# A change to a kernel

A Trainium2 kernel in Tile for eight cores. Each change is traced through the code before it is run; then its result is given, and at the end why.

## The inputs

From the reference program:

~~~python
kernel_name = 'mk_seq_preln_d1_jaxref_r8_727b3c'
_drawn_inputs = setup_float32
def setup_float32(seed: int=0):
    np.random.seed(seed)
    _w = jnp.asarray
    def _L0_attn_setup():
        import jax, jax.numpy as jnp
        import numpy as np
        EMBED_DIM = 128
        NUM_HEADS = 16
        HEAD_DIM = EMBED_DIM // NUM_HEADS
        FEATURE_EPS = 1e-06
        DEN_EPS = 1e-06
        key = jax.random.key(0)
        k_x, k_qw, k_qb, k_ow, k_ob = jax.random.split(key, 5)
        b, l = (2, 256)
        x = jax.random.normal(k_x, (b, l, EMBED_DIM), dtype=jnp.float32)
        s = 1.0 / np.sqrt(EMBED_DIM)
        qkv_w = jax.random.uniform(k_qw, (3 * EMBED_DIM, EMBED_DIM), minval=-s, maxval=s, dtype=jnp.float32)
        qkv_b = jax.random.uniform(k_qb, (3 * EMBED_DIM,), minval=-s, maxval=s, dtype=jnp.float32)
        out_w = jax.random.uniform(k_ow, (EMBED_DIM, EMBED_DIM), minval=-s, maxval=s, dtype=jnp.float32)
        out_b = jax.random.uniform(k_ob, (EMBED_DIM,), minval=-s, maxval=s, dtype=jnp.float32)
        return {'x': x, 'qkv_w': qkv_w, 'qkv_b': qkv_b, 'out_w': out_w, 'out_b': out_b}
    _L0_attn_in = _L0_attn_setup()
    def _L0_ffn_setup():
        import jax, jax.numpy as jnp
        import numpy as np
        B, S, D, E, K = (4, 256, 128, 8, 2)
        H = 4 * D
        key = jax.random.key(0)
        k0, k1, k2, k3 = jax.random.split(key, 4)
        x = jax.random.normal(k0, (B, S, D), dtype=jnp.float32)
        router_w = jax.random.normal(k1, (E, D), dtype=jnp.float32) * 0.02
        w1 = jax.random.normal(k2, (E, H, D), dtype=jnp.float32) * 0.02
        w2 = jax.random.normal(k3, (E, D, H), dtype=jnp.float32) * 0.02
        return {'x': x, 'router_w': router_w, 'w1': w1, 'w2': w2}
    _L0_ffn_in = _L0_ffn_setup()
    _d = {'L0_attn_x': _L0_attn_in['x'], 'L0_attn_qkv_w': _L0_attn_in['qkv_w'], 'L0_attn_qkv_b': _L0_attn_in['qkv_b'], 'L0_attn_out_w': _L0_attn_in['out_w'], 'L0_attn_out_b': _L0_attn_in['out_b'], 'L0_ffn_router_w': _L0_ffn_in['router_w'], 'L0_ffn_w1': _L0_ffn_in['w1'], 'L0_ffn_w2': _L0_ffn_in['w2']}
    _x0 = _d['L0_attn_x']
    _d['L0_attn_x'] = jax.random.normal(jax.random.fold_in(jax.random.key(0), 1), (4, 512, 128), dtype=_x0.dtype)
    del _x0
    return _d
def setup_float32(seed=0):
    import zlib
    import numpy as np
    out = dict(_drawn_inputs(seed))
    spreads = {}
    factors = {'L0_ffn_router_w': 5.241, 'L0_ffn_w1': 4.622, 'L0_ffn_w2': 4.574}
    for name, (base, spread) in spreads.items():
        noise = np.random.default_rng([zlib.crc32(name.encode()), seed]).standard_normal(out[name].shape)
        drawn = base * np.exp(spread * noise) if base else spread * noise
        out[name] = jnp.asarray(drawn.astype(out[name].dtype))
    for name, factor in factors.items():
        out[name] = (out[name] * factor).astype(out[name].dtype)
    return out
def setup_inputs():
    return {k: jnp.asarray(v).astype(jnp.bfloat16) for k, v in setup_float32(0).items()}
~~~

## The kernel

This version passes the check below.

~~~python
import numpy as np
import ml_dtypes
from concourse import mybir, bass
from concourse.libnrt import (
    PhysicalAddress,
    get_dma_mask_from_physical,
    logical_to_physical_core_id,
    TRN2_NUM_CORES_PER_NODE as NODE,
)
from concourse.kernels.custom_comms.operand import DstId, remote_transfer
BF = mybir.dt.bfloat16
F32 = mybir.dt.float32
ALU = mybir.AluOpType
ACTF = mybir.ActivationFunctionType
GROUPS = [list(range(8))]
def input_shard_spec():
    return {
        "L0_attn_x": (("core_a", "core_b"), None, None),
        "L0_ffn_w1": (("core_a", "core_b", "hbm"), None, None),
        "L0_ffn_w2": (("core_a", "core_b", "hbm"), None, None),
    }
def _consts():
    p = np.arange(128)
    ident = np.eye(128, dtype=np.float32)
    neg = np.where(p[:, None] > p[None, :], -1e30, 0.0)
    keep = np.where(p[:, None] > p[None, :], 0.0, 1.0)
    blk = ((p // 8)[:, None, None] == np.arange(16)[None, :, None]).astype(np.float32)
    blk = np.repeat(blk, 9, axis=2).reshape(128, 144)
    both = np.concatenate([np.zeros_like(blk), blk], axis=1)
    c = np.concatenate([ident, neg, keep, both], axis=1)
    return c.astype(ml_dtypes.bfloat16)
def kernel(tc, ins, outs):
    nc = tc.nc
    x, qkv_w, qkv_b = ins["L0_attn_x"], ins["L0_attn_qkv_w"], ins["L0_attn_qkv_b"]
    out_w, out_b = ins["L0_attn_out_w"], ins["L0_attn_out_b"]
    rw, w1, w2 = ins["L0_ffn_router_w"], ins["L0_ffn_w1"], ins["L0_ffn_w2"]
    out = outs[0]
    ctab = nc.inline_tensor(_consts(), name="ctab")
    par_v = nc.vector.snap(nc.vector.partition_id() % 2)
    par_p = nc.gpsimd.snap(nc.gpsimd.partition_id() % 2)
    with (
        tc.sbuf_pool(name="sb", bufs=1) as sb,
        tc.sbuf_pool(name="rot", bufs=2) as rot,
        tc.sbuf_pool(name="hid", bufs=3) as hid,
        tc.psum_pool(name="ps", bufs=1) as psm,
        tc.manual_schedule(),
    ):
        def T(name, shape, dt=BF):
            return sb.tile(shape, dt, name=name)
        count = iter(range(1000))
        def P(bank, shape, dt=F32):
            return psm.tile(shape, dt, name=f"p{next(count)}", offset=int(2048 * bank))
        x_sb = T("x_sb", [128, 4, 128])
        cst = T("cst", [128, 672])
        w1n = T("w1n", [128, 4, 128])
        wqn = T("wqn", [128, 3, 128])
        won = T("won", [128, 128])
        w2n = T("w2n", [128, 512])
        bias = T("bias", [128, 512])
        rwn = T("rwn", [8, 128])
        biasq = T("biasq", [128, 544])
        wqm = T("wqm", [128, 544])
        epsk = T("epsk", [128, 128])
        ones = T("ones", [128, 512])
        half = T("half", [128, 4], F32)
        nc.gpsimd.memset(bias[:], 0.0)
        nc.gpsimd.memset(bias[32:33, 0:256], 1e-6)
        nc.gpsimd.memset(biasq[:], 0.0)
        nc.vector.memset(ones[:], 1.0)
        nc.vector.memset(half[:], -0.5)
        nc.vector.memset(wqm[:], 0.0)
        nc.vector.memset(epsk[:], 1e-6)
        nc.sync.dma_start(out=x_sb[:], in_=x[0].rearrange("(t p) d -> p t d", p=128))
        nc.scalar.dma_start(out=cst[:], in_=ctab[:, :])
        nc.sync.dma_start(out=bias[0:1, 0:384], in_=qkv_b[:].unsqueeze(0))
        nc.scalar.dma_start(out=wqn[:], in_=qkv_w.rearrange("(p s) e -> p s e", s=3))
        nc.sync.dma_start(out=w1n[:], in_=w1[0].rearrange("(p c) d -> p c d", c=4))
        nc.sync.dma_start(out=w2n[:], in_=w2[0])
        nc.sync.dma_start(out=won[:], in_=out_w[:, :])
        nc.sync.dma_start(out=bias[0:1, 384:512], in_=out_b[:].unsqueeze(0))
        nc.sync.dma_start(out=rwn[:], in_=rw[:, :])
        gath = [nc.dram_tensor(f"gath{t}", [1024, 128], BF) for t in range(2)]
        ident = cst[:, 0:128]
        neg = cst[:, 128:256]
        keep = cst[:, 256:384]
        blkpair = cst[:, 384:672]
        blk = cst[:, 528:672]
        warm = T("warm", [128, 1], F32)
        identf = T("identf", [8, 8], F32)
        vx = [T(f"vx{i}", [128, n, 16, 9]) for i, n in enumerate((1, 1, 2))]
        nc.scalar.activation(warm[:], half[:, 0:1], ACTF.Gelu)
        for v in vx:
            nc.gpsimd.memset(v[:, :, :, 8:9], 1.0)
        w1t_me = T("w1t_me", [128, 4, 128])
        w2o = T("w2o", [128, 4, 128])
        w1t = T("w1t", [128, 8, 512])
        w2t = T("w2t", [128, 8, 512])
        wqt = T("wqt", [128, 384])
        rsum = T("rsum", [8, 1], F32)
        rwc = T("rwc", [8, 128], F32)
        rwt = T("rwt", [128, 8], F32)
        x_own = T("x_own", [128, 2, 128])
        st = T("st", [128, 4, 6], F32)
        mv = T("mv", [128, 4, 2], F32)
        ve = [T(f"ve{i}", [128, n], F32) for i, n in enumerate((1, 1, 2))]
        rstd = [T(f"rstd{i}", [128, n], F32) for i, n in enumerate((1, 1, 2))]
        keepe = T("keepe", [128, 128])
        ks = [T(f"ks{t}", [128, 16, 4], F32) for t in range(2)]
        kv1 = [T(f"kv1{t}", [128, 16, 9]) for t in range(2)]
        xn = [T(f"xn{i}", [128, n, 128]) for i, n in enumerate((1, 1, 2))]
        xnt = [T(f"xnt{i}", [128, n, 128]) for i, n in enumerate((1, 1, 3))]
        wot = xnt[2][:, 2, :]
        qk = [T(f"qk{t}", [128, 3, 128]) for t in range(2)]
        qr = [T(f"qr{t}", [128, 4, 128]) for t in range(2)]
        kpre = T("kpre", [128, 2, 128])
        kvm = T("kvm", [128, 2, 144])
        xn2t = T("xn2t", [128, 2, 128])
        res = [T(f"res{t}", [128, 128]) for t in range(2)]
        sc = [T(f"sc{t}", [128, 4, 4, 128]) for t in range(2)]
        def big(slot):
            return P(2 * slot, [128, 2, 4, 128])
        def fill(p, n, width=512):
            for _ in range(n):
                nc.tensor.matmul(p[:, 0].rearrange("p h q -> p (h q)")[:, 0:width], ones[:, 0:128], ones[:, 0:width],
                                 start=True, stop=True)
        def src(s):
            if s < 2:
                return x_sb[:, bass.ds(par_v * 2 + s, 1), :].rearrange("p o d -> p (o d)")
            return x_sb[:, s - 2, :]
        def bn(s):
            nc.vector.bn_stats(st[:, s, :], src(s))
        def aggr(s):
            nc.vector.bn_aggr(mv[:, s, :], st[:, s, :])
        def vee(i):
            lo, n = (0, 1, 2)[i], (1, 1, 2)[i]
            nc.vector.tensor_scalar(ve[i][:], mv[:, lo:lo + n, 1], 1e-5, None, op0=ALU.add)
            nc.gpsimd.tensor_tensor(rstd[i][:], ve[i][:], half[:, 0:n], ALU.pow)
        def norm(s):
            i, j = (s, 0) if s < 2 else (2, s - 2)
            nc.vector.tensor_scalar(xn[i][:, j, :], src(s), mv[:, s, 0:1], rstd[i][:, j:j + 1],
                                    op0=ALU.subtract, op1=ALU.mult)
        def xtrans(i):
            n = 1 if i < 2 else 2
            pt = P((5, 5, 4)[i], [128, n + (i == 2), 128], BF)
            for j in range(n):
                nc.tensor.transpose(pt[:, j, :], xn[i][:, j, :], ident)
            if i == 2:
                nc.tensor.transpose(pt[:, 2, :], won[:], ident)
            return pt
        pqk, pqr = {}, {}
        def headplanes(ap):
            return ap.rearrange("e (a x) -> e a x", a=4)[:, :, 0:128].rearrange("e a (g r) -> e a g r", g=4)[:, :, :, 0:8]
        def byhead(ap):
            return ap.rearrange("e (g a r) -> e a g r", g=4, a=4)
        def mm(out, l, r, start, stop):
            nc.tensor.matmul(out, l, r, start=start, stop=stop, skip_group_check=True)
        def bias_qk(t, n):
            mm(pqk[t][:, 0, :], bias[:, 0:128], ones[:, 0:128], True, False)
            mm(pqk[t][:, 1, :], bias[:, 128:256], ones[:, 0:128], False, False)
            mm(pqk[t][:, 2:2 + n, :], ones[:, 0:128],
               bias[:, 128:128 + 128 * n].rearrange("p (s f) -> p s f", s=n), False, False)
        def bias_qr(t):
            for a in range(4):
                mm(pqr[t][:, a, :], biasq[:, a * 128:a * 128 + 128], ones[:, 0:128], a == 0, False)
        def proj_qk(t, n):
            xt = xnt[t][:, 0, :]
            mm(pqk[t][:, 0, :], wqt[:, 0:128], xt, False, False)
            mm(pqk[t][:, 1, :], wqt[:, 128:256], xt, False, False)
            mm(pqk[t][:, 2:2 + n, :], xt, wqt[:, 128:128 + 128 * n].rearrange("p (s f) -> p s f", s=n), False, True)
        def proj_qr(t):
            for a in range(4):
                mm(pqr[t][:, a, :], wqm[:, a * 128:a * 128 + 128], xnt[t][:, 0, :], False, a == 3)
        def proj_v(t, p):
            mm(p[:, 0, :], ones[:, 0:128], bias[:, 256:384], True, False)
            mm(p[:, 0, :], xnt[t][:, 0, :], wqt[:, 256:384], False, True)
        def bias_pre():
            pqk["p"] = P(4, [128, 2, 2, 128])
            for j in range(2):
                mm(pqk["p"][:, j], ones[:, 0:128], bias[:, 128:384].rearrange("p (s f) -> p s f", s=2), j == 0, False)
        def proj_pre():
            for j in range(2):
                mm(pqk["p"][:, j], xnt[2][:, j, :], wqt[:, 128:384].rearrange("p (s f) -> p s f", s=2), False, j == 1)
        def qkevac(t):
            nc.vector.tensor_scalar(qk[t][:], pqk[t][:, 0:3], 1e-6, None, op0=ALU.max)
        def vevac(i, p):
            nc.scalar.activation(vx[i][:, :, :, 0:8], p.rearrange("p s (h e) -> p s h e", h=16), ACTF.Copy)
        def vslot(t):
            return vx[t][:, 0].rearrange("p h e -> p (h e)")
        def qrevac(t):
            nc.scalar.activation(qr[t][:], pqr[t][:], ACTF.Relu)
        def mask(p):
            for g2 in range(2):
                nc.tensor.matmul(p[:, g2], ident, neg.unsqueeze(1).broadcast_to([128, 4, 128]),
                                 start=True, stop=False)
        def sc_main(t, half_, p, first):
            for g2 in range(2):
                r = slice(32 * (half_ * 2 + g2), 32 * (half_ * 2 + g2) + 32)
                nc.tensor.matmul(p[:, g2], qk[t][r, 1, :], qr[t][r, :, :], start=first, stop=True)
        def eps_rows(t):
            k = qk[t][:, 2, :].rearrange("p (h e) -> p h e", h=16)
            for n in (4, 2, 1):
                a = ks[t][:, :, 0:n]
                nc.gpsimd.tensor_tensor(a, k[:, :, 0:n], k[:, :, n:2 * n], ALU.add)
                k = a
            nc.gpsimd.tensor_tensor(kv1[t][:], vx[t][:, 0], ks[t][:, :, 0:1].broadcast_to([128, 16, 9]), ALU.mult)
        def sc_act(t, half_, p):
            nc.scalar.activation(sc[t][:, half_ * 2:half_ * 2 + 2].rearrange("p g h q -> p (g h q)"),
                                 p[:].rearrange("p g h q -> p (g h q)"), ACTF.Relu)
        def sc_dve(t, half_, p):
            nc.vector.tensor_tensor(sc[t][:, half_ * 2:half_ * 2 + 2].rearrange("p g h q -> p (g h) q"),
                                    p[:].rearrange("p g h q -> p (g h) q"),
                                    keep.unsqueeze(1).broadcast_to([128, 8, 128]), ALU.mult)
        def state(z):
            ps = P((4, 4)[z], [128, 144])
            if z == 0:
                for s in range(2):
                    v = vx[2][:, s].rearrange("p h e -> p (h e)")
                    nc.tensor.matmul(ps[:], epsk[:], v, start=(s == 0), stop=False)
                    nc.tensor.matmul(ps[:], kpre[:, s, :], v, start=False, stop=(s == 1))
            else:
                nc.tensor.matmul(ps[:], qk[0][:, 2, :], vslot(0), start=True, stop=True)
            m = blk if z else blkpair[:, bass.ds(par_v * 144, 144)]
            nc.vector.tensor_tensor(kvm[:, z, :], ps[:], m, ALU.mult)
        pav = [None, None]
        def av(t, lo=0, hi=16):
            first = pav[t] is None
            if first:
                pav[t] = P((6, 4)[t], [128, 16, 9])
            for h in range(lo, hi):
                nc.tensor.matmul(pav[t][:, h, :], sc[t][:, h // 4, h % 4, :], vx[t][:, 0, h, :],
                                 start=(first and h == lo), stop=False, skip_group_check=True)
        def av_state(t):
            paf = pav[t][:].rearrange("p h e -> p (h e)")
            nc.tensor.matmul(paf, keepe[:], kv1[t][:].rearrange("p h e -> p (h e)"), start=False, stop=False,
                             skip_group_check=True)
            for z in range(t + 1):
                nc.tensor.matmul(paf, qk[t][:, 0, :], kvm[:, z, :], start=False, stop=(z == t),
                                 skip_group_check=True)
        at = [None, None]
        att = [None, None]
        rec = [None, None]
        def quot_a(t):
            rec[t] = rot.tile([128, 16], F32, name="rec")
            nc.vector.reciprocal(rec[t][:], pav[t][:, :, 8])
        def quot_b(t):
            at[t] = rot.tile([128, 16, 8], BF, name="at")
            nc.vector.scalar_tensor_tensor(at[t][:], rec[t][:].unsqueeze(2).broadcast_to([128, 16, 8]), 1e6,
                                           pav[t][:, :, 0:8], op0=ALU.min, op1=ALU.mult)
        px = [None, None]
        pxt = [None, None]
        def attrans(t):
            pt = P((5, 5)[t], [128, 128], BF)
            nc.tensor.transpose(pt[:], at[t][:].rearrange("p h e -> p (h e)"), ident)
            att[t] = rot.tile([128, 128], BF, name="att")
            nc.vector.tensor_copy(out=att[t][:], in_=pt[:])
        def resid(t):
            px[t] = P((7, 4)[t], [128, 128])
            nc.tensor.matmul(px[t][:], ident, x_own[:, t, :], start=True, stop=False)
            nc.tensor.matmul(px[t][:], ones[:, 0:128], bias[:, 384:512], start=False, stop=False)
        def oproj(t):
            nc.tensor.matmul(px[t][:], att[t][:], wot, start=False, stop=True)
        accs = [None, None]
        rs2 = [None, None]
        mv2 = [None, None]
        x2s = [None, None]
        def ln2a(t):
            st2 = rot.tile([128, 6], F32, name="st2")
            mv2[t] = rot.tile([128, 2], F32, name="mv2")
            ve2 = rot.tile([128, 1], F32, name="ve2")
            rs2[t] = rot.tile([128, 1], F32, name="rs2")
            nc.vector.bn_stats(st2[:], px[t][:])
            nc.vector.bn_aggr(mv2[t][:], st2[:])
            nc.vector.tensor_scalar(ve2[:], mv2[t][:, 1:2], 1e-5, None, op0=ALU.add)
            nc.gpsimd.tensor_tensor(rs2[t][:], ve2[:], half[:, 0:1], ALU.pow)
        def ln2b(t):
            x2 = rot.tile([128, 128], BF, name="x2")
            nc.vector.tensor_scalar(x2[:], px[t][:], mv2[t][:, 0:1], rs2[t][:], op0=ALU.subtract, op1=ALU.mult)
            x2s[t] = x2
        def ln2c(t):
            pt = P((5, 5)[t], [128, 128], BF)
            nc.tensor.transpose(pt[:], x2s[t][:], ident)
            nc.vector.tensor_copy(out=xn2t[:, t, :], in_=pt[:])
        def acc_init(t):
            accs[t] = rot.tile([128, 128], F32, name="acc")
            nc.scalar.activation(accs[t][:], px[t][:], ACTF.Copy)
        x1t = [None, None]
        def x1tr(t):
            p = P((6, 5)[t], [128, 128])
            nc.tensor.matmul(p[:], x_own[:, t, :], ident, start=True, stop=False)
            nc.tensor.matmul(p[:], bias[:, 384:512], ones[:, 0:128], start=False, stop=False)
            nc.tensor.matmul(p[:], wot, att[t][:], start=False, stop=True)
            x1t[t] = rot.tile([128, 128], F32, name="x1t")
            nc.scalar.activation(x1t[t][:], p[:], ACTF.Copy)
        us = [None, None]
        def logits(t):
            us[t] = P((6, 5)[t], [128, 8])
            nc.tensor.matmul(us[t][:], x1t[t][:], rwt[:], start=True, stop=True)
        gates = [None, None]
        gt = [{}, {}]
        def gate_a(t):
            u = us[t]
            for n in ("m8", "d8", "th", "e8", "ge", "g8"):
                gt[t][n] = rot.tile([128, 8], F32, name=n)
            gt[t]["es"] = rot.tile([128, 1], F32, name="es")
            m8, d8, th, ge = (gt[t][n] for n in ("m8", "d8", "th", "ge"))
            nc.vector.max(m8[:], u[:])
            nc.vector.tensor_scalar(d8[:], u[:], m8[:, 0:1], 0.5, op0=ALU.subtract, op1=ALU.mult)
            nc.vector.tensor_scalar(ge[:], u[:], m8[:, 1:2], None, op0=ALU.is_ge)
        def gate_act(t):
            nc.scalar.activation(gt[t]["th"][:], gt[t]["d8"][:], ACTF.Tanh, scale=rs2[t][:])
        def gate_b(t):
            th, e8, ge, g8, es = (gt[t][n] for n in ("th", "e8", "ge", "g8", "es"))
            nc.vector.tensor_scalar(th[:], th[:], -0.5, 0.5, op0=ALU.mult, op1=ALU.add)
            yield
            nc.vector.reciprocal(th[:], th[:])
            yield
            nc.vector.tensor_scalar(e8[:], th[:], -1.0, None, op0=ALU.add, op1=ALU.add, accum_out=es[:])
            yield
            nc.vector.reciprocal(es[:], es[:])
            yield
            nc.vector.scalar_tensor_tensor(g8[:], e8[:], es[:], ge[:], op0=ALU.mult, op1=ALU.mult)
            gates[t] = g8
            yield
        hs = {}
        def up(i):
            t, ep = divmod(i, 4)
            ph = phs.pop(i, None) or big(i % 2)
            for e2 in range(2):
                for c in range(4):
                    nc.tensor.matmul(ph[:, e2, c, :], w1t[:, ep * 2 + e2, c * 128:(c + 1) * 128], xn2t[:, t, :],
                                     start=True, stop=True)
            if i < 7:
                h = hid.tile([128, 2, 4, 128], BF, name="hT")
                nc.scalar.activation(h[:], ph[:], ACTF.Gelu)
                hs[i] = (h[:, 0], h[:, 1])
            else:
                two = [sb.tile([128, 4, 128], BF, name=f"hL{e2}") for e2 in range(2)]
                for e2 in range(2):
                    nc.scalar.activation(two[e2][:], ph[:, e2], ACTF.Gelu)
                hs[i] = (two[0][:], two[1][:])
        phs = {}
        ybs = [rot.tile([128, 128], F32, name="yb") for _ in range(2)]
        def down(i):
            t, ep = divmod(i, 4)
            x1, yb = accs[t], ybs[t]
            for e2 in range(2):
                e = ep * 2 + e2
                if e == 6:
                    nc.vector.tensor_tensor(x1[:], x1[:], yb[:], ALU.add)
                py = P(6 + e % 2 if t == 0 else 4 + e % 4, [128, 128])
                for c in range(4):
                    nc.tensor.matmul(py[:], hs[i][e2][:, c, :], w2t[:, e, c * 128:(c + 1) * 128],
                                     start=(c == 0), stop=(c == 3))
                g = gates[t][:, e:e + 1]
                if e == 1:
                    nc.vector.tensor_scalar(yb[:], py[:], g, None, op0=ALU.mult)
                else:
                    a = yb if e2 and e < 6 else x1
                    nc.vector.scalar_tensor_tensor(res[t][:] if e == 7 else a[:], py[:], g, a[:],
                                                   op0=ALU.mult, op1=ALU.add)
        with tc.collective(replica_groups=GROUPS, shared_outs=[w1t[:], w2t[:]], sems=2) as cc:
            dm = big(0)
            fill(dm, 5)
            pqr[0], pqk[0] = P(2, [128, 4, 128]), P(3, [128, 3, 128])
            bn(0)
            bn(2)
            aggr(0)
            vee(0)
            bn(3)
            aggr(2)
            aggr(3)
            vee(2)
            nc.scalar.activation(headplanes(biasq[0:1, :]), byhead(bias[0:1, 0:128]), ACTF.Copy)
            bias_qk(0, 1)
            pwq = P(4, [128, 3, 128], BF)
            for s in range(3):
                nc.tensor.transpose(pwq[:, s, :], wqn[:, s, :], ident)
            nc.scalar.activation(wqt[:].rearrange("e (p s) -> e s p", s=3), pwq[:], ACTF.Copy)
            pw1 = P(0, [128, 4, 128], BF)
            for c in range(4):
                nc.tensor.transpose(pw1[:, c, :], w1n[:, c, :], ident)
            norm(0)
            bn(1)
            pt0 = xtrans(0)
            bias_qr(0)
            nc.scalar.activation(w1t_me[:], pw1[:], ACTF.Copy)
            aggr(1)
            nc.vector.tensor_copy(out=headplanes(wqm[:]), in_=byhead(wqt[:, 0:128]))
            nc.vector.tensor_copy(out=xnt[0][:], in_=pt0[:])
            vee(1)
            norm(2)
            norm(3)
            nc.gpsimd.tensor_copy(out=identf[:], in_=cst[0:8, 0:8])
            cc.remote_dma_broadcast_einops(
                w1t[:], w1t_me[:].rearrange("p c f -> p (c f)"), remote_sem=cc.sems[0], repeat="R p f -> S p R f")
            nc.gpsimd.tensor_scalar(keepe[:], keep, 1e-6, None, op0=ALU.mult)
            proj_qr(0)
            proj_qk(0, 1)
            qrevac(0)
            qkevac(0)
            pv0 = P(6, [128, 1, 128])
            proj_v(0, pv0)
            vevac(0, pv0[:])
            nc.scalar.activation(rwc[:], rwn[:], ACTF.Copy, scale=-1.0 / 128, accum_out=rsum[:])
            pt2 = xtrans(2)
            pA0 = big(0)
            mask(pA0)
            norm(1)
            nc.vector.tensor_copy(out=xnt[2][:], in_=pt2[:])
            eps_rows(0)
            nc.gpsimd.tensor_copy(out=x_own[:], in_=x_sb[:, bass.ds(par_p * 2, 2), :])
            sc_main(0, 0, pA0, False)
            sc_act(0, 0, pA0)
            pt1 = xtrans(1)
            nc.vector.tensor_copy(out=xnt[1][:], in_=pt1[:])
            pw2 = P(7, [128, 4, 128], BF)
            for c in range(4):
                nc.tensor.transpose(pw2[:, c, :], w2n[:].rearrange("d (p c) -> d c p", c=4)[:, c, :], ident)
            nc.vector.tensor_copy(out=w2o[:], in_=pw2[:])
            cc.remote_dma_broadcast_einops(
                w2t[:], w2o[:].rearrange("p c f -> p (c f)"), remote_sem=cc.sems[1], repeat="R p f -> S p R f")
            pB0 = big(1)
            sc_main(0, 1, pB0, True)
            sc_dve(0, 1, pB0)
            bias_pre()
            proj_pre()
            nc.scalar.activation(kpre[:], pqk["p"][:, :, 0], ACTF.Relu)
            vevac(2, pqk["p"][:, :, 1])
            pqk[1] = P(5, [128, 4, 128])
            bias_qk(1, 2)
            proj_qk(1, 2)
            pqr[1] = P(7, [128, 4, 128])
            bias_qr(1)
            proj_qr(1)
            qrevac(1)
            av(0, 0, 8)
            qkevac(1)
            state(0)
            av(0, 8, 16)
            pA1, pB1 = big(0), big(1)
            mask(pA1)
            av_state(0)
            vevac(1, pqk[1][:, 3:4])
            nc.scalar.activation(rwc[:], rwn[:], ACTF.Identity, bias=rsum[:])
            sc_main(1, 0, pA1, False)
            sc_act(1, 0, pA1)
            quot_a(0)
            quot_b(0)
            state(1)
            mask(pB1)
            eps_rows(1)
            attrans(0)
            resid(0)
            sc_main(1, 1, pB1, False)
            nc.sync.dma_start(out=gath[0][0:256, :].rearrange("(p f) d -> p (f d)", p=128),
                              in_=x_own[:].rearrange("p t d -> p (t d)"))
            nc.sync.dma_start(out=gath[0][256:512, :].rearrange("(p f) d -> p (f d)", p=128),
                              in_=x_sb[:, 0:2].rearrange("p t d -> p (t d)"))
            for t, z in ((0, 1), (1, 0), (1, 1)):
                nc.sync.dma_start(out=gath[t][z * 512:(z + 1) * 512, :].rearrange("(p f) d -> p (f d)", p=128),
                                  in_=x_sb[:].rearrange("p t d -> p (t d)"))
            cc.wait_inc(cc.sems[0], 16, acquire=[w1t[:]])
            oproj(0)
            x1tr(0)
            ln2a(0)
            sc_act(1, 1, pB1)
            prw = P(5, [128, 8])
            nc.tensor.transpose(prw[:], rwc[:], identf[:])
            nc.vector.tensor_copy(out=rwt[:], in_=prw[:])
            fl = P(5, [128, 1, 4, 128])
            fill(fl, 2)
            logits(0)
            cc.wait_inc(cc.sems[1], 16, acquire=[w2t[:]])
            ln2b(0)
            ln2c(0)
            av(1)
            av_state(1)
            gate_a(0)
            gate_act(0)
            acc_init(0)
            quot_a(1)
            up(0)
            quot_b(1)
            attrans(1)
            up(1)
            resid(1)
            oproj(1)
            x1tr(1)
            ln2a(1)
            gb = gate_b(0)
            next(gb)
            next(gb)
            next(gb)
            next(gb)
            ln2b(1)
            next(gb)
            up(2)
            ln2c(1)
            down(0)
            up(3)
            logits(1)
            gate_a(1)
            gate_act(1)
            acc_init(1)
            down(1)
            for _ in gate_b(1):
                pass
            up(4)
            down(2)
            up(5)
            down(3)
        def gather(cg, t):
            recv = cg.sems[t]
            for arm in tc.SwitchCoreId([mybir.EngineType.Pool], n=NODE):
                me = arm.logical % 8
                dst = logical_to_physical_core_id(arm.logical - me, arm.node_id_4, trn_type="TRN2")
                ok = get_dma_mask_from_physical(arm.pa.phys, dst)
                eng = [e for e in range(16) if ok >> e & 1][-8:]
                pa = PhysicalAddress.from_phys(dst)
                cg.remote_dma_fused([remote_transfer(
                    dst_ids=[DstId(rid=pa.rid, pnc=pa.pnc)], dma_engine_mask=sum(1 << e for e in eng),
                    remote_sem=recv.sem, src=res[t][:], dst=gath[t][me * 128:(me + 1) * 128, :])])
                if me == 0:
                    cg.wait_inc(recv, 64, acquire=[gath[t][:, :]])
            nc.sync.dma_start(
                out=out.rearrange("b l d -> (b l) d").rearrange("(r t p) d -> t r (p d)", r=8, t=2)[t],
                in_=gath[t][:, :].rearrange("(r p) d -> r (p d)", r=8))
        with tc.collective(replica_groups=GROUPS, shared_outs=[gath[0][:, :], gath[1][:, :]], sems=2) as cg:
            gather(cg, 0)
            up(6)
            down(4)
            up(7)
            down(5)
            down(6)
            down(7)
            gather(cg, 1)
~~~

## The check

Each version is built for the chip and then run in the instruction-level simulator with its race detector on. The run must end, and the outputs must be finite and agree with the reference within bounds. A version can fail by a data race, a semaphore race, a deadlock, NaN or inf, wrong values, a read of memory that it has not written, or a refusal by the build. The simulator fills memory that was never written with NaN and refuses most reads of bytes that still belong to an earlier tile. Tile gives a tile its slot at its first write; tiles of one tag take their slots in the order in which the code first writes them, while other ready work may be reordered; a deadlock over slots is found when the kernel is built.

## Change 1, to the kernel above

~~~diff
--- before.py
+++ after.py
@@ -347,7 +347,7 @@
                 e = ep * 2 + e2
                 if e == 6:
                     nc.vector.tensor_tensor(x1[:], x1[:], yb[:], ALU.add)
-                py = P(6 + e % 2 if t == 0 else 4 + e % 4, [128, 128])
+                py = P(6 + e % 2 if i < 2 else 4 + e % 4, [128, 128])
                 for c in range(4):
                     nc.tensor.matmul(py[:], hs[i][e2][:, c, :], w2t[:, e, c * 128:(c + 1) * 128],
                                      start=(c == 0), stop=(c == 3))
@@ -426,32 +426,30 @@
             proj_pre()
             nc.scalar.activation(kpre[:], pqk["p"][:, :, 0], ACTF.Relu)
             vevac(2, pqk["p"][:, :, 1])
+            av(0, 0, 8)
             pqk[1] = P(5, [128, 4, 128])
             bias_qk(1, 2)
             proj_qk(1, 2)
+            qkevac(1)
             pqr[1] = P(7, [128, 4, 128])
             bias_qr(1)
+            state(0)
             proj_qr(1)
             qrevac(1)
-            av(0, 0, 8)
-            qkevac(1)
-            state(0)
             av(0, 8, 16)
-            pA1, pB1 = big(0), big(1)
-            mask(pA1)
             av_state(0)
             vevac(1, pqk[1][:, 3:4])
             nc.scalar.activation(rwc[:], rwn[:], ACTF.Identity, bias=rsum[:])
+            pA1, pB1 = big(0), big(1)
+            mask(pA1)
             sc_main(1, 0, pA1, False)
             sc_act(1, 0, pA1)
             quot_a(0)
             quot_b(0)
-            state(1)
-            mask(pB1)
             eps_rows(1)
             attrans(0)
             resid(0)
-            sc_main(1, 1, pB1, False)
+            state(1)
             nc.sync.dma_start(out=gath[0][0:256, :].rearrange("(p f) d -> p (f d)", p=128),
                               in_=x_own[:].rearrange("p t d -> p (t d)"))
             nc.sync.dma_start(out=gath[0][256:512, :].rearrange("(p f) d -> p (f d)", p=128),
@@ -463,6 +461,8 @@
             oproj(0)
             x1tr(0)
             ln2a(0)
+            mask(pB1)
+            sc_main(1, 1, pB1, False)
             sc_act(1, 1, pB1)
             prw = P(5, [128, 8])
             nc.tensor.transpose(prw[:], rwc[:], identf[:])
@@ -479,34 +479,38 @@
             gate_act(0)
             acc_init(0)
             quot_a(1)
+            quot_b(1)
+            gb = gate_b(0)
+            next(gb)
             up(0)
-            quot_b(1)
             attrans(1)
+            next(gb)
+            next(gb)
+            next(gb)
             up(1)
+            next(gb)
             resid(1)
             oproj(1)
             x1tr(1)
             ln2a(1)
-            gb = gate_b(0)
-            next(gb)
-            next(gb)
-            next(gb)
-            next(gb)
+            up(2)
             ln2b(1)
-            next(gb)
-            up(2)
-            ln2c(1)
+            acc_init(1)
             down(0)
             up(3)
             logits(1)
+            ln2c(1)
             gate_a(1)
             gate_act(1)
-            acc_init(1)
             down(1)
-            for _ in gate_b(1):
-                pass
+            gb = gate_b(1)
             up(4)
+            next(gb)
+            next(gb)
             down(2)
+            next(gb)
+            next(gb)
+            next(gb)
             up(5)
             down(3)
         def gather(cg, t):
~~~

### Trace

1. The diff, hunk by hunk.
 - `down`: the `py` bank test becomes `i < 2`. Pairs 2 and 3 of t=0 move from banks 6/7 to 4+e%4.
 - Attention section: `av(0, 0, 8)`, `qkevac(1)` and `state(0)` move earlier. `pA1`, `pB1` and `mask(pA1)` move after `av_state(0)`. `state(1)` moves after `resid(0)`.
 - `mask(pB1)` and `sc_main(1, 1, ...)` move after `ln2a(0)` (banks 2, 3).
 - Tail: `quot_b(1)` moves before `up(0)`, the five steps of `gate_b(0)` are spread, `up(2)` moves before `ln2b(1)`, `acc_init(1)` before `down(0)`, `ln2c(1)` after `logits(1)`, and `gate_b(1)` is spread over `up(4)` and `down(2)`.

2. `down` banks. i=0 gives e=0,1: banks 6, 7. i=1 gives e=2,3: banks 6, 7. i=2 gives e=4,5: banks 4, 5. i=3 gives e=6,7: banks 6, 7. i=7 gives e=6,7: banks 6, 7. Is bank 4 free at i=2? Its last tile is `px[1]`, read by `ln2a(1)`, `ln2b(1)` and `acc_init(1)`, all now before `down(0)`. It is free. Bank 5 depends on `us[1]` and the `ln2c(1)` tile; both have their readers in the code before `down(2)`.

3. Early `av(0, 0, 8)`. Heads 0 to 7 read `sc[0]` groups 0 and 1, written by `sc_act(0, 0, pA0)`, and `vx[0]`, written by `vevac(0, ...)`. Bank 6 held `pv0`, already read by that `vevac`. The start flag falls only on h=0, so the later calls add to or overwrite their own columns. Closed.

4. `state(0)` before `proj_qr(1)`. It takes bank 4 after `pqk["p"]`, whose readers `kpre` and `vevac(2, ...)` stand above. `qkevac(1)` reads planes 0 to 2 after `proj_qk(1, 2)` wrote all four. `vevac(1, ...)` reads plane 3 before `attrans(0)` takes bank 5. Closed.

5. `state(1)` after `resid(0)` uses bank 4, after the product from `state(0)` was read, and before `av(1)` takes that bank. `kvm[:, 1]` is first read in `av_state(1)`. `mask(pB1)` takes banks 2 and 3 after `sc_dve(0, 1, pB0)`; `sc_act(1, 1, pB1)` follows `sc_main`. `sc[1]` is complete before `av(1)`.

6. Does `gates[0]` exist at `down(0)`? One next before `up(0)`, three after `attrans(1)`, one after `up(1)`: five, and the fifth runs `gates[t] = g8`. For t=1 there are two and three, all before `down(4)`. `th` is written by `gate_act` before each first step. The fourth `hT` in `up(3)` follows `down(0)`, so the three slots suffice.

7. Bank 5 in the tail, in code order: `attrans(1)` tile, read by its copy; `x1tr(1)` tile, read by the `x1t` copy; then `us[t] = P((6, 5)[t], [128, 8])` for t=1, bank 5, written by the `logits(1)` matmul. Next stands `ln2c(1)`: `pt = P((5, 5)[t], [128, 128], BF)`, also bank 5, written by a transpose and read by `nc.vector.tensor_copy(out=xn2t[:, t, :], in_=pt[:])`. Only then does `gate_a(1)` read `u` three times on VectorE. Are the two lifetimes separate? They were before the change, where `ln2c(1)` preceded `logits(1)`. Now `us[1]` is still owed three reads when `pt` claims its bytes.

8. Following the waits. The transpose into `pt` needs bank 5, so it waits until `us[1]` is done with, namely after `nc.vector.max(m8[:], u[:])` and the two `tensor_scalar` reads. Those stand on VectorE behind the copy out of `pt`. The Trainium skill's PSUM page states that the VectorE queue is strict FIFO, and `tc.manual_schedule()` keeps the written order. The copy waits for the transpose, the transpose for `gate_a(1)`, and `gate_a(1)` stands behind the copy. That is a closed cycle.

9. Could a second slot open it? The pool has `bufs=1`, each `P` call fixes `offset=int(2048 * bank)`, and both offsets are 10240, so no other place exists. The cycle holds on every schedule.

10. Weighing. Steps 2 to 6 leave no fault. The overlap of `us[1]` and the `ln2c(1)` tile is certain, and takes the form of a circular wait over bank 5 that should surface at build time. A less likely form is a refused read of `us[1]` whose bytes were handed over. The forecast is a deadlock.

Verdict before the run: it deadlocks (chance of passing: 4 in 100).

### Result

The version deadlocked.

~~~text
concourse.bass_interp.DeadlockException: Deadlock detected!
Tile p38_533 (needed by I-534, InstMatmult from kernel.py::281) is waiting for a slot of tag 'offset=10240 bytes=2048 bufs=1 align_bytes=32' of pool 'ps' (bufs=1); all of that tag's slots are held by p37_531.
If the tiles on a line above must be live at the same time, raise bufs= for their tag or give some of them another tag.
If tiles on the same bytes must be live at the same time, give one of them other bytes, for example with offset= or a larger ring window.
Core 0, ins I-535, InstTensorCopy from kernel.py::282 deadlocked waiting for instruction I-534, InstMatmult from kernel.py::281 to complete in instruction I-535
Core 0, ins I-543, InstMax from kernel.py::306 deadlocked waiting for instruction I-535, InstTensorCopy from kernel.py::282 to start in instruction I-543
Core 0, ins I-544, InstTensorScalarPtr from kernel.py::307 deadlocked waiting for instruction I-543, InstMax from kernel.py::306 to complete in instruction I-544
Core 0, ins I-545, InstTensorScalarPtr from kernel.py::308 deadlocked waiting for instruction I-543, InstMax from kernel.py::306 to complete in instruction I-545
Core 0, ins I-545, InstTensorScalarPtr from kernel.py::308 deadlocked waiting for instruction I-544, InstTensorScalarPtr from kernel.py::307 to start in instruction I-545
Core 0, ins I-546, InstActivation from kernel.py::310 deadlocked waiting for instruction I-544, InstTensorScalarPtr from kernel.py::307 to complete in instruction I-546
Core 0, ins I-548, InstMatmult from kernel.py::352 deadlocked waiting for instruction I-534, InstMatmult from kernel.py::281 to start in instruction I-548
Core 0, ins I-549, InstMatmult from kernel.py::352 deadlocked waiting for instruction I-548, InstMatmult from kernel.py::352 to start in instruction I-549
Core 0, ins I-550, InstMatmult from kernel.py::352 deadlocked waiting for instruction I-549, InstMatmult from kernel.py::352 to start in instruction I-550
[cut]
~~~

## Trying a fix

Steps 7 and 8 found it: p38_533 is `pt` of `ln2c(1)`, p37_531 is `us[1]`. I-534 is the transpose, I-535 its copy, I-543 to I-545 the `gate_a(1)` reads. Those reads must precede the transpose; `logits(1)` can stay ahead of `ln2c(1)`, as the change wants.

~~~diff
--- before.py
+++ after.py
@@ -500,7 +500,7 @@
             up(3)
             logits(1)
-            ln2c(1)
             gate_a(1)
             gate_act(1)
+            ln2c(1)
             down(1)
             gb = gate_b(1)
~~~

All three VectorE reads of `us[1]` now precede the copy out of `pt`, so bank 5 frees before the transpose and the cycle opens. `xn2t[:, 1]` is still written before `up(4)`, and bank 5 is read out before `down(2)`. The three `hT` slots and the two-buffer `rot` tags keep their order. A second fault hidden in the moved attention section remains the main risk, but the bank order there recounts cleanly. Chance of passing: 91 in 100.

The patched version passed the check.

The run confirms that reading `us[1]` out before `pt` is written opens the cycle, and that the order passes; it was not run on a chip. The patch cures the fault. It gives up only the place of `ln2c(1)` ahead of the gate reads, so the copy out of `pt` now stands behind them on VectorE. "Those reads must precede the transpose" holds while `logits(1)` stays first and both tiles use bank 5. For t=0, `us[0]` has bank 6.

## Why change 1 failed

The deciding rule stands in the message: with `bufs=1`, a slot goes to the next tile only when its holder is done, so no reader of the holder may wait for the next tile. Before the change `ln2c(1)` preceded `logits(1)`: the copy out of `pt` was written before `us[1]` claimed bank 5, and the two lifetimes were separate.

On a chip. The build stops while the instructions are being ordered, so no program exists and nothing reaches a chip.

The trace in hindsight. Step 1 errs in passing: pair 3 of t=0 does not move, since `6 + e % 2` and `4 + e % 4` both give banks 6 and 7 for e=6, 7, as step 2 lists. Step 9's "on every schedule" holds for the code as written: the cycle needs the written VectorE order, which `tc.manual_schedule()` keeps, and the patched version, with the reads of `gate_a(1)` written ahead of the copy, passes with both tiles still in bank 5. Steps 7 and 8 decided it, and hold. Step 8's claim that `tc.manual_schedule()` "keeps the written order" is supported by the message for these instructions. The result settles step 10's doubt between a refused read and a circular wait. Steps 2 to 6 found no fault in the other moves, and the patched version, which keeps those moves, passed.

To carry over. When a reordering puts one fixed-offset tile's first write between the write and the last reads of another tile on the same bytes, list the tiles on those bytes in code order and check that no access still owed to one tile waits for the next one's first write, whether through its data or through the order of its engine. Two tiles read on the same engine, the next one first, are the plain case where `tc.manual_schedule()` keeps the written order.
